# A change to a kernel

A Trainium2 kernel in raw Bass. Each change is traced through the code before it is run; then its result is given, and at the end why.

## The inputs

The reference program's inputs, by name, type and shape:

~~~text
x: float32 [8, 100, 512]
ctx_1024: float32 [8, 722, 512]
mask_BxS2_bk0: bool [8, 722]
L0_ffn_gate: float32 [512, 16]
L0_ffn_W1: float32 [16, 512, 1024]
L0_ffn_b1: float32 [16, 1024]
L0_ffn_W2: float32 [16, 1024, 512]
L0_ffn_b2: float32 [16, 512]
L1_xattn_ln_x_g: float32 [512]
L1_xattn_ln_x_b: float32 [512]
L1_xattn_ln_l_g: float32 [512]
L1_xattn_ln_l_b: float32 [512]
L1_xattn_q_gamma: float32 [64]
L1_xattn_k_gamma: float32 [64]
L1_xattn_W_q: float32 [512, 512]
L1_xattn_W_kv: float32 [512, 1024]
L1_xattn_W_out: float32 [512, 512]
L1_xattn_b_out: float32 [512]
L1_ffn_Wg: float32 [4, 512]
L1_ffn_bg: float32 [4]
L1_ffn_Wi: float32 [2048, 512]
L1_ffn_Wo: float32 [512, 2048]
L1_ffn_A: float32 [4, 4, 512]
L1_ffn_B: float32 [4, 2048, 4]
~~~

## The kernel

This version passes the check below. Parts that the changes do not touch are left out, as marked.

~~~python
import numpy as np
import concourse.bass as bass
from concourse import mybir
from contextlib import ExitStack
FP32 = mybir.dt.float32
BF16 = mybir.dt.bfloat16
I32 = mybir.dt.int32
U32 = mybir.dt.uint32
ALU = mybir.AluOpType
ACT = mybir.ActivationFunctionType
AX = mybir.AxisListType.X
B, S, D = 8, 100, 512
C = 722
P = 128
KD = D // P
CT = -(-C // P)
CR = [min(P, C - P * t) for t in range(CT)]
NB = P // B
BL = -(-C // NB)
SK = 2
ST = S + SK * (NB - 1)
BIG = 1e30
EPS = 1e-5
def allocator(nc, ctx):
    used = []
    def clear():
        nc.clear_and_free_semaphores(used)
        nc.all_engine_barrier()
    ctx.callback(clear)
    def sb(name, shape, dt=FP32):
        return ctx.enter_context(nc.sbuf_tensor(name, shape, dt))
    def pb(name, shape):
        n = 1
        for m in shape[1:]:
            n *= m
        bank = ctx.enter_context(nc.psum_tensor(name, [P, 512], FP32))[0:shape[0], 0:n]
        return bank if len(shape) == 2 else bank.rearrange("p (a b) -> p a b", b=shape[2])
    def sem(name):
        used.append(nc.alloc_semaphore(name))
        return used[-1]
    return sb, pb, sem
def make_linker(eng, sem):
    def link(ins):
        sem[1] += 1
        ins.then_inc(sem[0], 1)
        eng.wait_ge(sem[0], sem[1])
    return link
def distances(nc, io, res):
    ctx = ExitStack()
    with ctx:
# ... lines 51 to 75 left out
        TPT = 3
        block = ctx.enter_context(nc.Block())
        def store(sp, b):
            sp.wait_ge(ds_ok, b + 1)
            sp.dma_start(res["dist"][b, 0:P * (CT - 1), :].rearrange("(t p) j -> p t j", p=P),
                         ds[:, b % 2, 0:CT - 1, :]).then_inc(ds_out[b % 2], 16)
            sp.dma_start(res["dist"][b, P * (CT - 1):C, :], ds[0:CR[-1], b % 2, CT - 1, :]).then_inc(ds_out[b % 2], 16)
# ... lines 83 to 99 left out
        def _(pool):
            pool.memset(ident[:, :], 0.0).then_inc(id0, 1)
            pool.memset(ones[:, :], 1.0).then_inc(on, 1)
            pool.wait_ge(id0, 1)
            pool.affine_select(out=ident[:, :], in_=ident[:, :], compare_op=ALU.not_equal, fill=1.0, base=0,
                               pattern=[[-1, P]], channel_multiplier=1).then_inc(id1, 1)
# ... lines 106 to 145 left out
        def roots(act, b):
            act.wait_ge(rs_ok, b + 1)
            if b >= 2:
                act.wait_ge(ds_out[b % 2], 32 * (b // 2))
            act.activation(ds[:, b % 2, :, :], d2[:, b % 2, :, :], ACT.Sqrt).then_inc(ds_ok, 1)
# ... lines 151 to 199 left out
def warp(nc, io, res):
    ctx = ExitStack()
    with ctx:
# ... lines 203 to 217 left out
        CH = ST // 5
# ... lines 219 to 229 left out
        U = len(ph)
        block = ctx.enter_context(nc.Block())
        def turn_rows(eng, copy, k):
            eng.wait_ge(scanned, ST)
            for a in range(k, BL + 1, 3):
                copy(reach_up[:, BL - a, :], reach[:, a, :]).then_inc(turned, 1)
        def rows_out(eng, copy, k):
            eng.wait_ge(scanned_r, ST)
            for a in range(k, BL, 3):
                copy(path_down[:, a, :], path[:, BL - a, :]).then_inc(row_out, 1)
        @block.sync
        def _(sp):
            sp.wait_ge(c_set, 1)
            for k in range(NB):
                r = BL if k < NB - 1 else last_rows
                sp.dma_start(cost[k * B:(k + 1) * B, 0:r, SK * k:SK * k + S],
                             res["dist"][:, k * BL:k * BL + r, :]).then_inc(c_in, 16)
# ... lines 247 to 251 left out
            for k in range(NB):
                r = BL if k < NB - 1 else last_rows
                sp.dma_start(res["path"][:, k * BL:k * BL + r, :],
                             path_down[k * B:(k + 1) * B, 0:r, SK * k:SK * k + S]).then_inc(p_out, 16)
# ... lines 256 to 277 left out
        def _(act):
            for s in range(SK, ST):
                act.wait_ge(handed, s - SK + 1)
                act.activation(reach[:, 0, s + 1:s + 2], ph[(s - SK) % U][:, 0:1], ACT.Identity, bias=topcol[:, 0:1]).then_inc(topped, 1)
            turn_rows(act, act.copy, 2)
            rows_out(act, act.copy, 2)
        def col(a, d):
            return a.rearrange("p a o -> p (a o)") if d == 2 else a.rearrange("p m a o -> p m (a o)")
        def col2(a):
            return a.rearrange("p a o -> p o a").broadcast_to([P, 2, BL + 2])
        @block.tensor
        def _(pe):
            pe.wait_ge(k2_set, 5)
            def hand(s, u):
                pe.wait_ge(scanned, s + 1)
                pe.matmul(ph[u][:, 0:1], down[:, :], reach[:, BL, s + 1:s + 2], start=True, stop=True).then_inc(handed, 1)
            for s in range(ST - SK):
                hand(s, s % U)
            def hand_back(n, s, u):
                pe.wait_ge(scanned_r, n + 1)
                pe.matmul(ph[u][:, 0:1], up[:, :], path[:, BL + 1, s:s + 1], start=True, stop=True).then_inc(handed_r, 1)
            for n in range(ST - SK):
                hand_back(n, ST - 1 - n, n % U)
        @block.vector
        def _(dve):
# ... lines 303 to 307 left out
            def step(s, u):
                if s:
                    dve.wait_ge(scanned, s)
                dve.tensor_tensor(step_min[:, :], col(reach[:, 1:BL + 1, s:s + 1], 2),
                                  col(reach[:, 0:BL, s:s + 1], 2), ALU.min).then_inc(least, 1)
                if u is not None:
                    dve.wait_ge(topped, s - SK + 1)
                dve.wait_ge(least, s + 1)
                dve.tensor_tensor_scan(col(reach[:, 1:BL + 1, s + 1:s + 2], 2), step_min[:, :],
                                       col(cost[:, :, s:s + 1], 2), reach[:, 0, s + 1:s + 2],
                                       ALU.min, ALU.add).then_inc(scanned, 1)
# ... lines 319 to 340 left out
            def back(n, s, u):
                if n:
                    dve.wait_ge(scanned_r, n)
                    dve.tensor_tensor(flow[:, :, :], col(move[:, :, :, s + 1:s + 2], 3),
                                      col2(path[:, :, s + 1:s + 2]), ALU.mult).then_inc(flowed, 1)
                    dve.wait_ge(flowed, n)
                    dve.tensor_tensor(into[:, :], flow[:, 0, 1:BL + 2], flow[:, 1, 0:BL + 1], ALU.add).then_inc(summed, 1)
                    dve.wait_ge(summed, n)
                if u is not None:
                    dve.wait_ge(handed_r, n - SK + 1)
                dve.tensor_tensor_scan(col(path[:, 1:BL + 2, s:s + 1], 2), col(rise[:, 0:BL + 1, s:s + 1], 2), into[:, :],
                                       0.0 if u is None else ph[u][:, 0:1], ALU.mult, ALU.add).then_inc(scanned_r, 1)
            for n in range(SK):
                back(n, ST - 1 - n, None)
# ... lines 355 to 357 left out
E_N, H = 16, 1024
HJ = H // P
TOPK = 3
SLOT_TILES = B * S * TOPK // P + E_N
XT = B * S
def layernorm_stats(link, dve, src, stats, mv, n):
    for i in range(n):
        ins = dve.bn_stats(stats[:, i, :], src[:, i, :])
    link(ins)
    for i in range(n):
        ins = dve.bn_aggr(mv[:, i, :], stats[:, i, :])
    link(ins)
# ... lines 370 to 390 left out
        before = sb("before", [S, S])
# ... lines 392 to 408 left out
        def _(sp):
            sp.dma_start(gate_w[:, :, :], io["gate"].rearrange("(k p) e -> p k e", p=P)).then_inc(gate_in, 16)
            for b in range(B):
                sp.dma_start(pathb[:, b * CT:b * CT + CT - 1, :],
                             res["path"][b, 0:P * (CT - 1), :].rearrange("(t p) j -> p t j", p=P)).then_inc(path_in, 16)
                sp.dma_start(pathb[0:CR[-1], b * CT + CT - 1, :], res["path"][b, P * (CT - 1):C, :]).then_inc(path_in, 16)
# ... lines 415 to 455 left out
        def _(act):
            act.wait_ge(var_ok, 1)
            act.activation(rstd[:, :], rstd[:, :], ACT.Sqrt).then_inc(st_ok, 1)
            act.wait_ge(sub_ok, 1)
            act.activation(prob[:, :, :], logit[:, :, :], ACT.Exp).then_inc(exp_ok, 1)
# ... lines 461 to 529 left out
INNER, HEADS, DH = 512, 8, 64
KC = P
NK = KC + S
NKD = C + S
# ... lines 534 to 559 left out
    def load(sp):
        sp.wait_ge(m0, 1)
        for t in range(CT):
            sp.dma_start(mask8[0:CR[t], t, :], io["maskT"][t * P:t * P + CR[t], :]).then_inc(m_in, 16)
# ... lines 564 to 578 left out
    def gather(pool):
        pool.wait_ge(idx_ok, 1)
        for b in range(B):
            pool.indirect_dma_start(out=res["rows_k"][:, b, :], out_offset=None, in_=io["ctx"].rearrange("b c d -> (b c) d"),
                                    in_offset=bass.IndirectOffsetOnAxis(ap=idx[:, b:b + 1], axis=0)).then_inc(g_in, 16)
    def ranks(pe):
        pe.wait_ge(cs, 7)
        pe.wait_ge(kept_ok, 1)
        pe.matmul(prk[:, :], lower[:, :], kept[:, :, :].rearrange("p t b -> p (t b)"), start=True, stop=True).then_inc(rk_ok, 1)
        pe.matmul(ptk[:, :], onesb[:, :], kept[:, :, :].rearrange("p t b -> p (t b)"), start=True, stop=True).then_inc(rk_ok, 1)
    def choose(pe, b):
        pe.wait_ge(sel_ok, b + 1)
        if b >= 2:
            pe.wait_ge(idx_rd, b - 1)
        for t in range(CT):
            pe.matmul(pidx[b % 2][:, :], sel[b % 2][:, t, :], where[:, t, :], start=t == 0, stop=t == CT - 1)
        for t in range(CT):
            ins = pe.matmul(pfil[b % 2][:, :], onesb[:, :], sel[b % 2][:, t, :], start=t == 0, stop=t == CT - 1)
        ins.then_inc(idx_mm, 1)
    def root(act):
        act.wait_ge(vark, 1)
        act.activation(rstd[:, :], rstd[:, :], ACT.Sqrt).then_inc(sqk, 1)
    def read_index(dve, b):
        dve.wait_ge(idx_mm, b + 1)
        dve.tensor_copy(idxf[:, b:b + 1], pidx[b % 2][:, 0:1])
        dve.tensor_copy(t128[:, b:b + 1], pidx[b % 2][:, 1:2])
        dve.tensor_scalar(kbias[:, b, 0:KC], pfil[b % 2][0:S, :], -BIG, BIG, ALU.mult, ALU.add).then_inc(idx_rd, 1)
# ... lines 606 to 646 left out
    def free(act):
        act.wait_ge(idx_rd, B)
    return load, constants, gather, ranks, choose, root, rows, free
def experts(nc, io, res):
    ctx = ExitStack()
    with ctx:
# ... lines 653 to 661 left out
        NY = 8
        yk = sb("yk", [P, NY, D])
        NX = 4
        xg = [yk[:, u, :] for u in range(NX)]
        NH = 4
        banks = [pb(f"phid{i}", [P, D]) for i in range(NH)]
        ph = [bank[:, 0:P] for bank in banks]
        py = pb("py", [P, D])
# ... lines 670 to 677 left out
        TAIL = SLOT_TILES - SLOT_TILES % NX
        HEAD = 2 * B
        block = ctx.enter_context(nc.Block())
        first_tile = res["table"]
        def tiles_of(eng, e):
            a = eng.value_load(first_tile[0:1, bass.ds(e, 1)], min_val=0, max_val=SLOT_TILES - 1)
            b = eng.value_load(first_tile[0:1, bass.ds(e + 1, 1)], min_val=1, max_val=SLOT_TILES)
            return a, b
        @block.sync
        def _(sp):
            def load(e, u):
                sp.dma_start(W1[u][:, :, :], io["W1"][bass.ds(e, 1), :, :].rearrange("o (k p) h -> p (o k) h", p=P)).then_inc(w_in[u], 16)
                sp.dma_start(W2[u][:, :, :], io["W2"][bass.ds(e, 1), :, :].rearrange("o (j p) d -> p (o j) d", p=P)).then_inc(w_in[u], 16)
                sp.dma_start(b2[u][:, :], io["b2"][bass.ds(e, 1), :].broadcast_to([P, D])).then_inc(w_in[u], 16)
            def load_x(w, u, wait=True):
                if wait:
                    sp.wait_ge(xt_mm, w + (1 - NX))
                sp.dma_start(xg[u][:, :], res["xg"][bass.ds(w * P, P), :]).then_inc(xg_in[u], 16)
# ... lines 696 to 715 left out
            def turn(w, u, wait=True):
                pe.wait_ge(xg_in[u], NX * (w - u) + 16)
                if wait:
                    pe.wait_ge(xt_ok, w - 1)
                for k in range(KD):
                    ins = pe.transpose(ptx[u % 2][:, k * P:(k + 1) * P], xg[u][:, k * P:(k + 1) * P], ident[:, :])
                ins.then_inc(xt_mm, 1)
            turn(0, 0, False)
            turn(1, 1, False)
            ranks(pe)
            for b in range(B):
                if b:
                    turn(2 * b, 2 * b % NX)
                    turn(2 * b + 1, (2 * b + 1) % NX)
                choose(pe, b)
            with pe.Fori(HEAD, TAIL - 1, NX) as w:
                for u in range(NX):
                    turn(w + u, u)
            for w in range(TAIL, SLOT_TILES):
                turn(w, w % NX)
            with pe.Fori(0, E_N - 1, 2) as e:
                for u in range(2):
                    t0, t1 = tiles_of(pe, e + u)
                    with pe.Fori(t0, t1) as w:
                        pe.wait_ge(w_in[u], 24 * e + 48)
                        pe.wait_ge(xt_ok, w + 1)
                        for j in range(HJ + 2):
                            if j < HJ:
                                pe.wait_ge(relu_ok, 8 * w + j + 1)
                                for k in range(KD):
                                    ins = pe.matmul(ph[j % NH][:, :], W1[u][:, k, j * P:(j + 1) * P],
                                                    xgT[:, bass.ds(w, 1), k * P:(k + 1) * P].rearrange("p o t -> p (o t)"), start=k == 0, stop=k == KD - 1)
                                ins.then_inc(h_mm, 1)
                            if j >= 2:
                                if j == 2:
                                    pe.wait_ge(y_ok, w + 1)
                                pe.wait_ge(relu_ok, 8 * w + j - 2 + 1 + NH)
                                ins = pe.matmul(py[:, :], hT[:, j - 2, :], W2[u][:, j - 2, :], start=j == 2, stop=j == HJ + 1)
                        ins.then_inc(y_mm, 1)
        @block.scalar
        def _(act):
            def keep(w, u):
                act.wait_ge(xt_mm, w + 1)
                act.copy(xgT[:, bass.ds(w, 1), :].rearrange("p o t -> p (o t)"), ptx[u][:, :]).then_inc(xt_ok, 1)
            with act.Fori(0, SLOT_TILES - 1, 2) as w:
                for u in range(2):
                    keep(w + u, u)
            root(act)
            act.wait_ge(b1_in, 16)
            free(act)
            act.memzero(hT[:, 0, :]).then_inc(relu_ok, NH)
            with act.Fori(0, E_N - 1, 2) as e:
                for u in range(2):
                    t0, t1 = tiles_of(act, e + u)
                    with act.Fori(t0, t1) as w:
                        for j in range(HJ):
                            act.wait_ge(h_mm, 8 * w + j + 1)
                            act.activation(hT[:, j, :], ph[j % NH][:, :], ACT.Relu,
                                           bias=b1[:, bass.ds((e + u) * HJ + j, 1)]).then_inc(relu_ok, 1)
        @block.vector
        def _(dve):
            dve.sem_inc(y_ok, 1)
            keep_all(dve, make_linker(dve, res["dve_chain"]))
            with dve.Fori(0, E_N - 1, 2) as e:
                for u in range(2):
                    t0, t1 = tiles_of(dve, e + u)
                    with dve.Fori(t0, t1) as w:
                        dve.wait_ge(w_in[u], 24 * e + 48)
                        dve.wait_ge(y_mm, w + 1)
                        dve.wait_ge(y_free, w + 1)
                        dve.tensor_tensor(y[:, :], py[:, :], b2[u][:, :], ALU.add).then_inc(y_ok, 1)
            for i in range(TOPK * B):
                b, k = i // TOPK, i % TOPK
                dve.wait_ge(yk_in[i % NY], 16 * (i // NY + 1))
                if k:
                    dve.wait_ge(added, i)
                dve.scalar_tensor_tensor(x_sb[:, b, :], yk[0:S, i % NY, :], res["gates"][:, k, b:b + 1], x_sb[:, b, :],
                                         ALU.mult, ALU.add).then_inc(added, 1)
        @block.gpsimd
        def _(pool):
            constants(pool)
            gather_kept(pool)
            last = pool.value_load(first_tile[0:1, E_N:E_N + 1], min_val=E_N, max_val=SLOT_TILES)
            pool.sem_inc(y_free, 1)
            with pool.Fori(0, last) as w:
                pool.wait_ge(y_ok, w + 2)
                pool.dma_start(res["yg"][bass.ds(w * P, P), :], y[:, :]).then_inc(y_out, 16)
                pool.wait_ge(y_out, 16 * w + 16)
                pool.sem_inc(y_free, 1)
            for i in range(TOPK * B):
                b, k = i // TOPK, i % TOPK
                if i >= NY:
                    pool.wait_ge(added, i - NY + 1)
                pool.indirect_dma_start(out=yk[0:S, i % NY, :], out_offset=None, in_=res["yg"],
                                        in_offset=bass.IndirectOffsetOnAxis(ap=res["slots"][:, k * B + b:k * B + b + 1], axis=0)).then_inc(yk_in[i % NY], 16)
def attend(nc, io, res):
    ctx = ExitStack()
    with ctx:
        sb, pb, sem = allocator(nc, ctx)
        x_sb, ident, rows, lat = res["x"], res["ident"], res["rows_k"], res["lat"]
        Wq, Wkv, Wo = res["Wq"], res["Wkv"], res["Wo"]
        vec, qk_scale, bout = res["vec"], res["qk_scale"], res["bout"]
        stats, mv, rstd = sb("stats_e", [S, B, 6]), sb("mv_e", [S, B, 2]), sb("rstd_e", [S, B])
        st_g, st_l = sb("st_g", [P, D]), sb("st_l", [S, D])
        kb = [sb(f"kb{u}", [S, NK]) for u in range(2)]
        lnT = sb("lnT", [P, KD, NK])
        qkn = sb("qkn", [P, 3, D])
        NR = [S, S, P]
        sq = sb("sq", [P, D])
        ssq = sb("ssq", [P, 3, HEADS])
        half = sb("half", [P, HEADS])
        rn = sb("rn", [P, 3, HEADS])
        v = [sb(f"v{u}", [P, 2, D]) for u in range(2)]
        kT = [sb(f"kT{u}", [P, KD, NK]) for u in range(2)]
        qT = [sb(f"qT{u}", [P, KD, S]) for u in range(2)]
        sc = [sb(f"sc{i}", [S, NK]) for i in range(2)]
        pr = [sb(f"pr{i}", [S, NK]) for i in range(2)]
        prT = [sb(f"prT{i}", [P, 2, S]) for i in range(2)]
        least = [sb(f"least{u}", [S, HEADS]) for u in range(2)]
        total = [sb(f"total{u}", [S, HEADS]) for u in range(2)]
        rtot = sb("rtot", [S, HEADS])
        took = sem("took")
        o = sb("o", [S, D])
        oT = sb("oT", [P, KD, S])
        att = res["att"]
        bt = pb("bt", [P, D])
        bk = [pb(f"bk{i}", [P, D]) for i in range(2)]
        bs = [pb(f"bs{i}", [S, NK]) for i in range(2)]
        bp = [pb(f"bp{i}", [P, 2 * S]) for i in range(2)]
        bo = pb("bo", [S, D])
        w_in = res["attn_in"]
        var_ok, root_ok = sem("var_e"), sem("root_e")
        (staged, t_mm, t_free, k_mm, sq_ok, ss_ok, pow_ok, unit_ok, s_mm, least_ok, exp_ok, p_mm, pv_mm, o_ok, setup) = (
            sem(n) for n in ("staged", "t_mm", "t_free", "k_mm", "sq_ok", "ss_ok", "pow_ok", "unit_ok", "s_mm", "least_ok",
                             "exp_oke", "p_mm", "pv_mm", "o_ok", "setup"))
        k_free = [sem(f"k_free{i}") for i in range(2)]
        pt_ok = [sem("pt_oke0"), sem("pt_oke1")]
        ln_ok, sums, rt_ok = sem("ln_ok"), sem("sums"), sem("rt_ok")
        gammas = sb("gammas", [P, 2])
        block = ctx.enter_context(nc.Block())
        LAT = KC
        def rows_T(pe, n, idx):
            src, r = ((st_g, P), (st_l, S))[idx]
            pe.wait_ge(staged, n + 1)
            if not (isinstance(n, int) and n == 0 and idx == 0):
                pe.wait_ge(t_free, 6 * n + idx)
            for k in range(KD):
                ins = pe.transpose(bt[:, k * P:k * P + r], src[:, k * P:(k + 1) * P], ident[0:r, 0:r])
            ins.then_inc(t_mm, 1)
        def product(pe, n, idx):
            c0, c1 = (LAT, NK) if idx in (0, 1, 3) else (0, KC)
            w = Wq[:, :, :] if idx == 0 else Wkv[:, :, 0:D] if idx in (1, 2) else Wkv[:, :, D:2 * D]
            pe.wait_ge(t_free, 6 * n + 2)
            if not (isinstance(n, int) and n == 0 and idx < 2):
                pe.wait_ge(k_free[idx % 2], 3 * n + idx // 2)
            for k in range(KD):
                ins = pe.matmul(bk[idx % 2][0:c1 - c0, :], lnT[:, k, c0:c1], w[:, k, :], start=k == 0, stop=k == KD - 1)
            ins.then_inc(k_mm, 2 if isinstance(n, int) and n == 0 and idx == 4 else 1)
        def unit_T(pe, n, i):
            r = NR[i]
            pe.wait_ge(unit_ok, 3 * n + i + 1)
            pe.wait_ge(t_free, 6 * n + 2 + i)
            for k in range(KD):
                ins = pe.transpose(bt[:, k * P:k * P + r], qkn[0:r, i, k * P:(k + 1) * P], ident[0:r, 0:r])
            ins.then_inc(t_mm, 2 if isinstance(n, int) and n == 0 and i == 2 else 1)
        def scores(pe, b, u, h):
            pe.wait_ge(least_ok, 8 * b + h + 1)
            lo = DH * (h % 2)
            pe.matmul(bs[h % 2][:, :], qT[u][lo:lo + DH, h // 2, :], kT[u][lo:lo + DH, h // 2, :], start=True, stop=True).then_inc(s_mm, 1)
        def probs_T(pe, b, h):
            pe.wait_ge(exp_ok, 8 * b + h + 3)
            pe.wait_ge(pt_ok[h % 2], 4 * b + h // 2 + 1)
            pe.transpose(bp[h % 2][:, 0:S], pr[h % 2][:, 0:KC], ident[0:S, 0:S])
            pe.transpose(bp[h % 2][0:S, S:2 * S], pr[h % 2][:, KC:NK], ident[0:S, 0:S]).then_inc(p_mm, 1)
        def values(pe, b, u, h):
            pe.wait_ge(pt_ok[h % 2], 4 * b + h // 2 + 2)
            pe.matmul(bo[:, h * DH:(h + 1) * DH], prT[h % 2][:, 0, :], v[u][:, 0, h * DH:(h + 1) * DH], start=True, stop=False)
            pe.matmul(bo[:, h * DH:(h + 1) * DH], prT[h % 2][0:S, 1, :], v[u][0:S, 1, h * DH:(h + 1) * DH], start=False, stop=True).then_inc(pv_mm, 1)
        @block.tensor
        def _(pe):
            def prepare(n, i):
                if i < 2:
                    rows_T(pe, n, i)
                elif i < 7:
                    product(pe, n, i - 2)
                else:
                    unit_T(pe, n, i - 7)
            def sums_T(b, last):
                pe.wait_ge(o_ok, b + 2)
                pe.wait_ge(t_free, 6 * b + (6 if last else 11))
                for k in range(KD):
                    ins = pe.transpose(bt[:, k * P:k * P + S], o[:, k * P:(k + 1) * P], ident[0:S, 0:S])
                ins.then_inc(t_mm, 1)
            def project(b, last):
                pe.wait_ge(t_free, 6 * b + (7 if last else 12))
                pe.wait_ge(k_free[1], 3 * b + (3 if last else 5))
                for k in range(KD):
                    ins = pe.matmul(bk[1][0:S, :], oT[:, k, :], Wo[:, k, :], start=k == 0, stop=k == KD - 1)
                ins.then_inc(k_mm, 1)
            def batch(b, u, first, last):
                pe.wait_ge(t_free, 6 * b + 5)
                scores(pe, b, u, 0)
                scores(pe, b, u, 1)
                if not first:
                    sums_T(b - 1, False)
                for h in range(HEADS):
                    if not last:
                        prepare(b + 1, h)
                    if h == 0 and not first:
                        project(b - 1, False)
                    probs_T(pe, b, h)
                    if h + 2 < HEADS:
                        scores(pe, b, u, h + 2)
                    if h == 0:
                        pe.wait_ge(k_free[1], 3 * b + 2)
                        pe.wait_ge(k_free[0], 3 * b + 3)
                        pe.wait_ge(o_ok, b + 1)
                    if h >= 1:
                        values(pe, b, u, h - 1)
                values(pe, b, u, HEADS - 1)
                if not last:
                    prepare(b + 1, 8)
                    prepare(b + 1, 9)
            pe.wait_ge(w_in, 48)
            pe.sem_inc(p_mm, 2)
            pe.sem_inc(pv_mm, 2)
            for i in range(10):
                prepare(0, i)
            batch(0, 0, True, False)
            with pe.Fori(1, B - 2, 2) as b:
                for u in range(2):
                    batch(b + u, 1 - u, False, False)
            batch(B - 1, 1, False, True)
            sums_T(B - 1, True)
            project(B - 1, True)
        @block.sync
        def _(sp):
            sp.dma_start(vec[:, :, :], io["vec"]).then_inc(res["vec_in"], 16)
            sp.dma_start(gammas[:, :], io["gammas"]).then_inc(res["vec_in"], 16)
            sp.dma_start(bout[:, :], io["bout"].rearrange("(o d) -> o d", o=1).broadcast_to([S, D])).then_inc(res["vec_in"], 16)
            sp.dma_start(Wq[:, :, :], io["Wq"].rearrange("(k p) n -> p k n", p=P)).then_inc(w_in, 16)
            sp.dma_start(Wkv[:, :, :], io["Wkv"].rearrange("(k p) n -> p k n", p=P)).then_inc(w_in, 16)
            sp.dma_start(Wo[:, :, :], io["Wout"].rearrange("(k p) n -> p k n", p=P)).then_inc(w_in, 16)
        @block.gpsimd
        def _(pool):
            def stage(n, u):
                if not (isinstance(n, int) and n == 0):
                    pool.wait_ge(t_mm, 6 * n - 4)
                    pool.wait_ge(least_ok, 8 * n - 6)
                pool.tensor_copy(st_g[:, :], rows[:, bass.ds(n, 1), :].rearrange("p o d -> p (o d)"))
                pool.tensor_copy(st_l[:, :], lat[:, bass.ds(n, 1), :].rearrange("p o d -> p (o d)"))
                pool.tensor_copy(kb[u][:, :], res["kbias"][:, bass.ds(n, 1), :].rearrange("p o d -> p (o d)")).then_inc(staged, 1)
            def norms(n):
                for i in range(3):
                    r = NR[i]
                    pool.wait_ge(k_free[i % 2], 3 * n + 1 + i // 2)
                    if not (isinstance(n, int) and n == 0 and i == 0):
                        pool.wait_ge(ss_ok, 3 * n + i)
                    pool.tensor_tensor(sq[0:r, :], qkn[0:r, i, :], qkn[0:r, i, :], ALU.mult).then_inc(sq_ok, 1)
                    pool.wait_ge(ss_ok, 3 * n + i + 1)
                    pool.tensor_tensor(rn[0:r, i, :], ssq[0:r, i, :], half[0:r, :], ALU.pow).then_inc(pow_ok, 1)
            pool.memset(half[:, :], -0.5).then_inc(setup, 1)
            pool.wait_ge(setup, 1)
            pool.wait_ge(ln_ok, 1)
            stage(0, 0)
            norms(0)
            with pool.Fori(1, B - 2, 2) as n:
                for u in range(2):
                    stage(n + u, 1 - u)
                    norms(n + u)
            stage(B - 1, 1)
            norms(B - 1)
        @block.scalar
        def _(act):
            def soft(b, u, h):
                act.wait_ge(least_ok, 8 * b + h + 3)
                act.wait_ge(p_mm, 8 * b + h + 1)
                act.activation(pr[h % 2][:, :], sc[h % 2][:, :], ACT.Exp, bias=least[u][:, h:h + 1], scale=-1.0,
                               accum_out=total[u][:, h:h + 1]).then_inc(exp_ok, 1)
            def keep_probs(b, h):
                act.wait_ge(p_mm, 8 * b + h + 3)
                act.wait_ge(pv_mm, 8 * b + h + 1)
                act.activation(prT[1][:, 0, :], bp[1][:, 0:S], ACT.Copy)
                act.activation(prT[1][0:S, 1, :], bp[1][0:S, S:2 * S], ACT.Copy).then_inc(pt_ok[1], 1)
            def prepare(n, u, i):
                first = isinstance(n, int) and n == 0
                if i == 1:
                    act.wait_ge(t_mm, 6 * n + 2)
                    for k in range(KD):
                        ins = act.activation(lnT[:, k, LAT:NK], bt[:, k * P:k * P + S], ACT.Identity,
                                             scale=vec[:, 2, k:k + 1], bias=vec[:, 3, k:k + 1])
                    ins.then_inc(t_free, 1)
                if i == 2:
                    act.wait_ge(k_mm, 6 * n + 1)
                    act.activation(qkn[0:S, 0, :], bk[0][0:S, :], ACT.Copy).then_inc(k_free[0], 1)
                if i == 4:
                    act.wait_ge(k_mm, 6 * n + 3)
                    act.activation(qkn[:, 2, :], bk[0][:, :], ACT.Copy).then_inc(k_free[0], 1)
                if i == 5:
                    act.wait_ge(k_mm, 6 * n + 4)
                    act.activation(v[u][0:S, 1, :], bk[1][0:S, :], ACT.Copy).then_inc(k_free[1], 2 if first else 1)
                if i == 6:
                    act.wait_ge(k_mm, 6 * n + 5)
                    act.activation(v[u][:, 0, :], bk[0][:, :], ACT.Copy).then_inc(k_free[0], 1)
                if i == 7:
                    act.wait_ge(t_mm, 6 * n + 3)
                    act.activation(qT[u][:, :, :], bt[:, :].rearrange("p (k s) -> p k s", k=KD)[:, :, 0:S], ACT.Copy,
                                   scale=qk_scale[:, 0:1]).then_inc(t_free, 1)
                if i == 9:
                    act.wait_ge(t_mm, 6 * n + 5)
                    act.activation(kT[u][:, :, 0:KC], bt[:, :].rearrange("p (k s) -> p k s", k=KD), ACT.Copy).then_inc(t_free, 2 if first else 1)
            def batch(b, u, first, last):
                soft(b, u, 0)
                for h in range(HEADS):
                    if h + 1 < HEADS:
                        soft(b, u, h + 1)
                    if not last:
                        prepare(b + 1, 1 - u, h)
                    if h % 2:
                        keep_probs(b, h)
                if not last:
                    prepare(b + 1, 1 - u, 9)
            act.wait_ge(var_ok, 1)
            act.activation(rstd[:, :], rstd[:, :], ACT.Sqrt).then_inc(root_ok, 1)
            act.wait_ge(var_ok, 2)
            act.activation(rstd[:, :], rstd[:, :], ACT.Sqrt).then_inc(root_ok, 1)
            act.wait_ge(w_in, 48)
            act.wait_ge(res["vec_in"], 48)
            act.wait_ge(res["vec_ok"], 1)
            act.sem_inc(exp_ok, 2)
            act.sem_inc(pt_ok[1], 1)
            for i in range(10):
                prepare(0, 0, i)
            batch(0, 0, True, False)
            with act.Fori(1, B - 2, 2) as b:
                for u in range(2):
                    batch(b + u, 1 - u, False, False)
            batch(B - 1, 1, False, True)
        @block.vector
        def _(dve):
            link = make_linker(dve, res["dve_chain"])
            def reduce(n, i):
                r = NR[i]
                dve.wait_ge(sq_ok, 3 * n + i + 1)
                dve.tensor_reduce(ssq[0:r, i, :], sq[0:r, :].rearrange("p (h d) -> p h d", d=DH), AX, ALU.add).then_inc(sums, 1)
                dve.wait_ge(sums, 3 * n + i + 1)
                dve.tensor_scalar(ssq[0:r, i, :], ssq[0:r, i, :], 1.0 / DH, 1e-16, ALU.mult, ALU.max).then_inc(ss_ok, 1)
            def unit(n, i):
                r = NR[i]
                dve.wait_ge(pow_ok, 3 * n + i + 1)
                q = qkn[0:r, i, :].rearrange("p (h d) -> p h d", d=DH)
                dve.tensor_tensor(q, q, rn[0:r, i, :].unsqueeze(2).broadcast_to([r, HEADS, DH]), ALU.mult).then_inc(unit_ok, 1)
            def prepare(n, u, i):
                if i == 0:
                    dve.wait_ge(t_mm, 6 * n + 1)
                    for k in range(KD):
                        ins = dve.tensor_scalar(lnT[:, k, 0:KC], bt[:, k * P:(k + 1) * P], vec[:, 0, k:k + 1], vec[:, 1, k:k + 1],
                                                ALU.mult, ALU.add)
                    ins.then_inc(t_free, 1)
                if i == 3:
                    dve.wait_ge(k_mm, 6 * n + 2)
                    dve.tensor_copy(qkn[0:S, 1, :], bk[1][0:S, :]).then_inc(k_free[1], 1)
                    reduce(n, 0)
                if i == 4:
                    unit(n, 0)
                    reduce(n, 1)
                if i == 5:
                    unit(n, 1)
                    reduce(n, 2)
                if i == 6:
                    unit(n, 2)
                if i == 8:
                    dve.wait_ge(t_mm, 6 * n + 4)
                    dve.tensor_copy(kT[u][:, :, LAT:NK], bt[:, :].rearrange("p (k s) -> p k s", k=KD)[:, :, 0:S]).then_inc(t_free, 1)
            def lowest(b, u, h):
                dve.wait_ge(s_mm, 8 * b + h + 1)
                dve.wait_ge(exp_ok, 8 * b + h + 1)
                dve.sem_inc(took, 1)
                dve.tensor_tensor_reduce(out=sc[h % 2][:, :], in0=bs[h % 2][:, :], in1=kb[u][:, :], scale=1.0, scalar=3e38,
                                         op0=ALU.add, op1=ALU.min, accum_out=least[u][:, h:h + 1]).then_inc(least_ok, 1)
            def keep_probs(b, h):
                dve.wait_ge(p_mm, 8 * b + h + 3)
                dve.wait_ge(pv_mm, 8 * b + h + 1)
                dve.tensor_copy(prT[0][:, 0, :], bp[0][:, 0:S])
                dve.tensor_copy(prT[0][0:S, 1, :], bp[0][0:S, S:2 * S]).then_inc(pt_ok[0], 1)
            def sums_over(b, u):
                dve.wait_ge(exp_ok, 8 * b + 10)
                dve.reciprocal(rtot[:, :], total[u][:, :]).then_inc(rt_ok, 1)
                dve.wait_ge(rt_ok, b + 1)
                dve.wait_ge(pv_mm, 8 * b + 10)
                dve.wait_ge(t_mm, 6 * b + 6)
                dve.tensor_tensor(o[:, :].rearrange("p (h d) -> p h d", d=DH), bo[:, :].rearrange("p (h d) -> p h d", d=DH),
                                  rtot[:, :].unsqueeze(2).broadcast_to([S, HEADS, DH]), ALU.mult).then_inc(o_ok, 1)
            def sums_kept(b, last):
                dve.wait_ge(t_mm, 6 * b + (7 if last else 12))
                dve.tensor_copy(oT[:, :, :], bt[:, :].rearrange("p (k s) -> p k s", k=KD)[:, :, 0:S]).then_inc(t_free, 1)
            def add_bias(b, last):
                dve.wait_ge(k_mm, 6 * b + (7 if last else 12))
                dve.tensor_tensor(att[:, bass.ds(b, 1), :].rearrange("p o d -> p (o d)"), bk[1][0:S, :], bout[:, :], ALU.add).then_inc(k_free[1], 1)
            def batch(b, u, first, last):
                lowest(b, u, 0)
                if not first:
                    sums_over(b - 1, 1 - u)
                for h in range(HEADS):
                    if h + 1 < HEADS:
                        lowest(b, u, h + 1)
                    if h == 0 and not first:
                        sums_kept(b - 1, False)
                    if not last:
                        prepare(b + 1, 1 - u, h)
                    if h == 0 and not first:
                        add_bias(b - 1, False)
                    if h % 2 == 0:
                        keep_probs(b, h)
                if not last:
                    prepare(b + 1, 1 - u, 8)
            for i in range(2):
                src = x_sb if i == 0 else lat
                layernorm_stats(link, dve, src, stats, mv, B)
                dve.tensor_scalar(rstd[:, :], mv[:, :, 1], EPS, None, ALU.add).then_inc(var_ok, 1)
                dve.wait_ge(root_ok, i + 1)
                link(dve.reciprocal(rstd[:, :], rstd[:, :]))
                for b in range(B):
                    ins = dve.tensor_scalar(lat[:, b, :], src[:, b, :], mv[:, b, 0:1], rstd[:, b:b + 1], ALU.subtract, ALU.mult)
                link(ins)
            dve.sem_inc(ln_ok, 1)
            dve.wait_ge(res["vec_in"], 48)
            dve.scalar_tensor_tensor(qk_scale[:, :], gammas[:, 0:1], -DH ** -0.5, gammas[:, 1:2], ALU.mult, ALU.mult).then_inc(res["vec_ok"], 1)
            dve.sem_inc(least_ok, 2)
            dve.sem_inc(pt_ok[0], 1)
            dve.sem_inc(o_ok, 1)
            for i in range(10):
                prepare(0, 0, i)
            batch(0, 0, True, False)
            with dve.Fori(1, B - 2, 2) as b:
                for u in range(2):
                    batch(b + u, 1 - u, False, False)
            batch(B - 1, 1, False, True)
            sums_over(B - 1, 1)
            sums_kept(B - 1, True)
            add_bias(B - 1, True)
def attend_full(nc, io, res):
    NT = CT + 1
    KR = CR + [S]
    STEPS = NT + 2 * NT + 1 + NT + 1 + 3 * HEADS + 2
    HALF = NKD // 2
    FIRST_T = 512 // S
    ctx = ExitStack()
    with ctx:
        sb, pb, sem = allocator(nc, ctx)
        ident, lat = res["ident"], res["lat"]
        Wq, Wkv, Wo = res["Wq"], res["Wkv"], res["Wo"]
        vec, qk_scale, bout, att = res["vec"], res["qk_scale"], res["bout"], res["att"]
        stats, mv, rstd = sb("stats_d", [P, CT, 6]), sb("mv_d", [P, CT, 2]), sb("rstd_d", [P, CT])
        rows = sb("rows_d", [P, NT, D])
        vals = sb("vals_d", [P, NT, D])
        q = sb("q_d", [S, D])
        lnT = sb("lnT_d", [P, KD, NKD])
        qT = sb("qT_d", [P, KD, S])
        mask8 = sb("mask8_d", [S, C], mybir.dt.uint8)
        bias = sb("bias_d", [S, NKD])
        ssq, rn, half = sb("ssq_d", [P, HEADS]), sb("rn_d", [P, HEADS]), sb("half_d", [P, HEADS])
        sc, pr = sb("sc_d", [S, NKD]), sb("pr_d", [S, NKD])
        prT = sb("prT_d", [P, NT, S])
        low, least, total, rtot = sb("low_d", [S, 2]), sb("least_d", [S, 1]), sb("total_d", [S, HEADS]), sb("rtot_d", [S, HEADS])
        took = sem("took_d")
        o, oT = sb("o_d", [S, D]), sb("oT_d", [P, KD, S])
        bt, b0, b1, p0, p1, bo = (pb(n, [P, 512]) for n in ("bt_d", "b0_d", "b1_d", "p0_d", "p1_d", "bo_d"))
        d_in, batch_done, pe_turn, dve_turn, ask_act, act_did, ask_pool, pool_did, hset = (sem(n) for n in (
            "d_in", "batch_done", "pe_turn", "dve_turn", "ask_act", "act_did", "ask_pool", "pool_did", "hset"))
        block = ctx.enter_context(nc.Block())
        cols = [P * t for t in range(CT)] + [C]
        def each_full(eng, body):
            with eng.Fori(0, B) as b:
                f = eng.value_load(res["flag"][0:1, bass.ds(b, 1)], min_val=0, max_val=1)
                r = eng.value_load(res["runs"][0:1, bass.ds(b, 1)], min_val=0, max_val=B - 1)
                with eng.If(f == 1):
                    body(b, r)
        @block.sync
        def _(sp):
            def body(b, r):
                sp.wait_ge(batch_done, r + 1)
                sp.dma_start(rows[:, 0:CT - 1, :], io["ctx"][bass.ds(b, 1), 0:P * (CT - 1), :].rearrange("o (t p) d -> p (o t) d", p=P)).then_inc(d_in, 16)
                sp.dma_start(rows[0:CR[-1], CT - 1, :], io["ctx"][bass.ds(b, 1), P * (CT - 1):C, :].rearrange("o p d -> (o p) d")).then_inc(d_in, 16)
                sp.dma_start(mask8[:, :], io["mask"][bass.ds(b, 1), :].broadcast_to([S, C])).then_inc(d_in, 16)
            each_full(sp, body)
        @block.tensor
        def _(pe):
            def body(b, r):
                n = [0]
                def turn(work):
                    n[0] += 1
                    pe.wait_ge(dve_turn, STEPS * r + n[0])
                    work().then_inc(pe_turn, 1)
                def turned(dst, src, rr):
                    def work():
                        for k in range(KD):
                            ins = pe.transpose(dst[:, k * P:k * P + rr], src[:, k * P:(k + 1) * P], ident[0:rr, 0:rr])
                        return ins
                    return work
                def times(dst, lhs, w):
                    def work():
                        for k in range(KD):
                            ins = pe.matmul(dst, lhs(k), w[:, k, :], start=k == 0, stop=k == KD - 1)
                        return ins
                    return work
                for t in range(NT):
                    turn(turned(bt, rows[0:KR[t], t, :], KR[t]))
                for t in range(NT):
                    for w in (Wkv[:, :, 0:D], Wkv[:, :, D:2 * D]):
                        turn(times(b0[0:KR[t], :], lambda k: lnT[:, k, cols[t]:cols[t] + KR[t]], w))
                turn(times(b0[0:S, :], lambda k: lnT[:, k, C:NKD], Wq))
                for t in range(NT):
                    turn(turned(bt, rows[0:KR[t], t, :], KR[t]))
                turn(turned(bt, q[:, :], S))
                for h in range(HEADS):
                    lo, c, hd = DH * (h % 2), h // 2, slice(h * DH, (h + 1) * DH)
                    def scores():
                        pe.matmul(b0[0:S, 0:HALF], qT[lo:lo + DH, c, :], lnT[lo:lo + DH, c, 0:HALF], start=True, stop=True)
                        return pe.matmul(b1[0:S, 0:HALF], qT[lo:lo + DH, c, :], lnT[lo:lo + DH, c, HALF:NKD], start=True, stop=True)
                    def probs():
                        for t in range(NT):
                            dst, k = (p0, t) if t < FIRST_T else (p1, t - FIRST_T)
                            ins = pe.transpose(dst[0:KR[t], k * S:(k + 1) * S], pr[:, cols[t]:cols[t] + KR[t]], ident[0:S, 0:S])
                        return ins
                    def sums():
                        for t in range(NT):
                            ins = pe.matmul(bo[0:S, hd], prT[0:KR[t], t, :], vals[0:KR[t], t, hd], start=t == 0, stop=t == NT - 1)
                        return ins
                    turn(scores)
                    turn(probs)
                    turn(sums)
                turn(turned(bt, o[:, :], S))
                turn(times(b0[0:S, :], lambda k: oT[:, k, :], Wo))
                assert n[0] == STEPS
            each_full(pe, body)
        @block.scalar
        def _(act):
            def body(b, r):
                act.wait_ge(ask_act, (HEADS + 1) * r + 1)
                act.activation(rstd[:, :], rstd[:, :], ACT.Sqrt).then_inc(act_did, 1)
                for h in range(HEADS):
                    act.wait_ge(ask_act, (HEADS + 1) * r + h + 2)
                    act.activation(pr[:, :], sc[:, :], ACT.Exp, bias=least[:, 0:1], scale=-1.0, accum_out=total[:, h:h + 1]).then_inc(act_did, 1)
            each_full(act, body)
        @block.gpsimd
        def _(pool):
            pool.memset(half[:, :], -0.5).then_inc(hset, 1)
            pool.wait_ge(hset, 1)
            def body(b, r):
                for t in range(NT + 1):
                    n = KR[t] if t < NT else S
                    pool.wait_ge(ask_pool, (NT + 1) * r + t + 1)
                    pool.tensor_tensor(rn[0:n, :], ssq[0:n, :], half[0:n, :], ALU.pow).then_inc(pool_did, 1)
            each_full(pool, body)
        @block.vector
        def _(dve):
            dve.memset(rows[:, CT - 1, :], 0.0)
            dve.memset(rstd[:, :], 1.0)
            dve.drain()
            dve.sem_inc(batch_done, 1)
            def body(b, r):
                n, a, g = [0], [0], [0]
                def give():
                    dve.drain().then_inc(dve_turn, 1)
                def take():
                    n[0] += 1
                    dve.wait_ge(pe_turn, STEPS * r + n[0])
                    dve.sem_inc(took, 1)
                def ask(who, s_ask, s_did, per, count):
                    dve.drain().then_inc(s_ask, 1)
                    count[0] += 1
                    dve.wait_ge(s_did, per * r + count[0])
                    dve.sem_inc(took, 1)
                dve.wait_ge(d_in, 48 * r + 48)
                for t in range(CT):
                    dve.bn_stats(stats[0:CR[t], t, :], rows[0:CR[t], t, :])
                dve.drain()
                for t in range(CT):
                    dve.bn_aggr(mv[0:CR[t], t, :], stats[0:CR[t], t, :])
                dve.drain()
                for t in range(CT):
                    dve.tensor_scalar(rstd[0:CR[t], t:t + 1], mv[0:CR[t], t, 1:2], EPS, None, ALU.add)
                ask(None, ask_act, act_did, HEADS + 1, a)
                dve.reciprocal(rstd[:, :], rstd[:, :])
                dve.drain()
                for t in range(CT):
                    dve.tensor_scalar(rows[0:CR[t], t, :], rows[0:CR[t], t, :], mv[0:CR[t], t, 0:1], rstd[0:CR[t], t:t + 1], ALU.subtract, ALU.mult)
                dve.tensor_copy(rows[0:S, CT, :], lat[:, bass.ds(b, 1), :].rearrange("p o d -> p (o d)"))
                dve.tensor_copy(bias[:, 0:C], mask8[:, :])
                dve.drain()
# ... lines 1307 to 1309 left out
                for t in range(NT):
                    take()
                    i = 0 if t < CT else 2
                    for k in range(KD):
                        dve.tensor_scalar(lnT[:, k, cols[t]:cols[t] + KR[t]], bt[:, k * P:k * P + KR[t]], vec[:, i, k:k + 1],
                                          vec[:, i + 1, k:k + 1], ALU.mult, ALU.add)
                    give()
                def unit(x, rr):
                    xh = x.rearrange("p (h d) -> p h d", d=DH)
                    dve.tensor_tensor(sc[0:S, 0:D] if rr == S else prT[0:rr, 0:6, :].rearrange("p t s -> p (t s)")[:, 0:D], x, x, ALU.mult)
                    sq = (sc[0:S, 0:D] if rr == S else prT[0:rr, 0:6, :].rearrange("p t s -> p (t s)")[:, 0:D]).rearrange("p (h d) -> p h d", d=DH)
                    dve.drain()
                    dve.tensor_reduce(ssq[0:rr, :], sq, AX, ALU.add)
                    dve.drain()
                    dve.tensor_scalar(ssq[0:rr, :], ssq[0:rr, :], 1.0 / DH, 1e-16, ALU.mult, ALU.max)
                    ask(None, ask_pool, pool_did, NT + 1, g)
                    dve.tensor_tensor(xh, xh, rn[0:rr, :].unsqueeze(2).broadcast_to([rr, HEADS, DH]), ALU.mult)
# ... lines 1327 to 1347 left out
                for h in range(HEADS):
# ... lines 1349 to 1357 left out
                    for t in range(NT):
                        src, k = (p0, t) if t < FIRST_T else (p1, t - FIRST_T)
                        dve.tensor_copy(prT[0:KR[t], t, :], src[0:KR[t], k * S:(k + 1) * S])
                    give()
# ... lines 1362 to 1379 left out
F, E_L, R_L = 2048, 4, 4
FJ = F // P
ER = E_L * R_L
def feed_forward(nc, io, res):
    ctx = ExitStack()
    with ctx:
# ... lines 1386 to 1408 left out
        NBK = 3
# ... lines 1410 to 1419 left out
        def _(sp):
            sp.dma_start(WgA[:, :, :], io["WgA"].rearrange("(k p) e -> p k e", p=P)).then_inc(w_in, 16)
            sp.dma_start(bg[:, :], io["bg"].rearrange("(o e) -> o e", o=1).broadcast_to([S, E_L])).then_inc(w_in, 16)
            for i in range(2):
                sp.dma_start(Bt[32 * i:32 * i + ER, :], io["Bt"]).then_inc(w_in, 16)
            sp.dma_start(Wi[:, :, :], io["WiT"].rearrange("(k p) f -> p k f", p=P)).then_inc(wi_in, 16)
            sp.dma_start(WoT[:, :, :], io["WoT"].rearrange("(j p) d -> p j d", p=P)).then_inc(wo_in, 16)
            for b in range(B):
                sp.wait_ge(acc_rd, b + 1)
                sp.dma_start(io["out"][b], x_sb[:, b, :]).then_inc(out_s, 16)
            sp.wait_ge(out_s, 16 * B)
        @block.gpsimd
        def _(pool):
            pool.iota(iota_e[:, :], pattern=[[1, E_L]], base=0, channel_multiplier=0,
                      allow_small_or_imprecise_dtypes=True).then_inc(cs, 1)
            pool.memset(low[:, :, :], 0.0).then_inc(cs, 1)
            pool.memset(score[:, :, :], -1.0).then_inc(cs, 1)
            for i in range(2 * FJ):
                pool.wait_ge(read2, i + 1)
                if i >= 3:
                    pool.wait_ge(acc_mm, i - 2)
                pool.tensor_tensor(hs[i % 3][:, :], h1[i % 2][:, :], h2[i % 2][:, :], ALU.add).then_inc(hs_ok, 1)
        @block.scalar
        def _(act):
            act.wait_ge(var_ok, 1)
            act.activation(rstd[:, :], rstd[:, :], ACT.Sqrt).then_inc(root_ok, 1)
            act.wait_ge(sub_ok, 1)
            act.activation(score[:, :, 0:E_L], score[:, :, 0:E_L], ACT.Exp).then_inc(exp_ok, 1)
# ... lines 1448 to 1476 left out
            def base(i):
                g, f = i // FJ, i % FJ
                if i >= NBK:
                    pe.wait_ge(read2, i - NBK + 1)
                for k in range(KD):
                    pe.matmul(bank[i % NBK][:, 0:NT4], Wi[:, k, f * P:(f + 1) * P], xT[:, k, g * NT4:(g + 1) * NT4], start=k == 0, stop=False)
                pe.matmul(bank[i % NBK][:, 0:NT4], Bt[0:ER, f * P:(f + 1) * P], lowT[0:ER, g * NT4:(g + 1) * NT4], start=False, stop=True).then_inc(base_mm, 1)
            def second(i):
                g, f = i // FJ, i % FJ
                pe.wait_ge(read1, i + 1)
                pe.matmul(bank[i % NBK][:, 0:NT4], Bt[32:32 + ER, f * P:(f + 1) * P], lowT[32:32 + ER, g * NT4:(g + 1) * NT4],
                          start=False, stop=True, skip_group_check=True).then_inc(d_mm, 1)
            def down(i):
                g, f = i // FJ, i % FJ
                pe.wait_ge(hs_ok, i + 1)
                if g and f == 0:
                    pe.wait_ge(acc_rd, 4)
                for j in range(4):
                    ins = pe.matmul(acc[j][0:S, :], hs[i % 3][:, j * S:(j + 1) * S], WoT[:, f, :], start=f == 0, stop=f == FJ - 1)
                ins.then_inc(acc_mm, 1)
# ... lines 1497 to 1561 left out
            def weigh(i, k):
                g = i // FJ
                dve.wait_ge((base_mm, d_mm)[k], i + 1)
                if i >= 2:
                    dve.wait_ge(hs_ok, i - 1)
                dve.scalar_tensor_tensor((h1, h2)[k][i % 2][:, :], bank[i % NBK][:, 0:NT4], 0.0, wb[k][:, g * NT4:(g + 1) * NT4],
                                         ALU.max, ALU.mult).then_inc((read1, read2)[k], 1)
            def finish(g):
                dve.wait_ge(acc_mm, FJ * (g + 1))
                for j in range(4):
                    dve.tensor_tensor(x_sb[:, 4 * g + j, :], x_sb[:, 4 * g + j, :], acc[j][0:S, :], ALU.add).then_inc(acc_rd, 1)
# ... lines 1573 to 1581 left out
def build(nc, io, scratch):
    ctx = ExitStack()
    with ctx:
# ... lines 1585 to 1596 left out
        with ExitStack() as rows:
            res["ctx_rows"] = rows.enter_context(nc.sbuf_tensor("ctx_rows", [P, B * CT, D], FP32))
# ... lines 1599 to 1604 left out
        with ExitStack() as attn:
            def at(name, shape):
                return attn.enter_context(nc.sbuf_tensor(name, shape, FP32))
# ... lines 1608 to 1613 left out
def kernel(**inputs):
# ... lines 1615 to 1637 left out
    io = {n: nc.dram_tensor("in_" + n, a.shape, _mybir.dt.from_np(a.dtype), kind="ExternalInput").ap() for n, a in arrays.items()}
    io["out"] = nc.dram_tensor("out", (8, 100, 512), FP32, kind="ExternalOutput").ap()
    sc = {"dist": nc.dram_tensor("dist", (8, 722, 100), FP32, kind="Internal").ap(),
          "xg": nc.dram_tensor("xg", (SLOT_TILES * P, D), FP32, kind="Internal").ap(),
          "yg": nc.dram_tensor("yg", (SLOT_TILES * P, D), FP32, kind="Internal").ap(),
          "path": nc.dram_tensor("path", (8, 722, 100), BF16, kind="Internal").ap()}
# ... lines 1644 to 1647 left out
~~~

## The check

Each version is built for the chip and then run in the instruction-level simulator with its race detector on. The run must end, and the outputs must be finite and agree with the reference within bounds. A version can fail by a data race, a semaphore race, a deadlock, NaN or inf, wrong values, a read of memory that it has not written, or a refusal by the build. The simulator fills memory that was never written with NaN and refuses most reads of bytes that still belong to an earlier tile.

## Change 1, to the kernel above

~~~diff
--- before.py
+++ after.py
@@ -896,10 +896,10 @@
             def prepare(n, i):
                 if i < 2:
                     rows_T(pe, n, i)
-                elif i < 7:
-                    product(pe, n, i - 2)
+                elif i in (5, 7, 9):
+                    unit_T(pe, n, (i - 5) // 2)
                 else:
-                    unit_T(pe, n, i - 7)
+                    product(pe, n, i - 2 if i < 5 else i // 2)
             def sums_T(b, last):
                 pe.wait_ge(o_ok, b + 2)
                 pe.wait_ge(t_free, 6 * b + (6 if last else 11))
@@ -1011,13 +1011,13 @@
                 if i == 4:
                     act.wait_ge(k_mm, 6 * n + 3)
                     act.activation(qkn[:, 2, :], bk[0][:, :], ACT.Copy).then_inc(k_free[0], 1)
-                if i == 5:
+                if i == 6:
                     act.wait_ge(k_mm, 6 * n + 4)
                     act.activation(v[u][0:S, 1, :], bk[1][0:S, :], ACT.Copy).then_inc(k_free[1], 2 if first else 1)
-                if i == 6:
+                if i == 8:
                     act.wait_ge(k_mm, 6 * n + 5)
                     act.activation(v[u][:, 0, :], bk[0][:, :], ACT.Copy).then_inc(k_free[0], 1)
-                if i == 7:
+                if i == 5:
                     act.wait_ge(t_mm, 6 * n + 3)
                     act.activation(qT[u][:, :, :], bt[:, :].rearrange("p (k s) -> p k s", k=KD)[:, :, 0:S], ACT.Copy,
                                    scale=qk_scale[:, 0:1]).then_inc(t_free, 1)
@@ -1034,6 +1034,7 @@
                     if h % 2:
                         keep_probs(b, h)
                 if not last:
+                    prepare(b + 1, 1 - u, 8)
                     prepare(b + 1, 1 - u, 9)
             act.wait_ge(var_ok, 1)
             act.activation(rstd[:, :], rstd[:, :], ACT.Sqrt).then_inc(root_ok, 1)
@@ -1084,7 +1085,7 @@
                     reduce(n, 2)
                 if i == 6:
                     unit(n, 2)
-                if i == 8:
+                if i == 7:
                     dve.wait_ge(t_mm, 6 * n + 4)
                     dve.tensor_copy(kT[u][:, :, LAT:NK], bt[:, :].rearrange("p (k s) -> p k s", k=KD)[:, :, 0:S]).then_inc(t_free, 1)
             def lowest(b, u, h):
@@ -1127,8 +1128,6 @@
                         add_bias(b - 1, False)
                     if h % 2 == 0:
                         keep_probs(b, h)
-                if not last:
-                    prepare(b + 1, 1 - u, 8)
             for i in range(2):
                 src = x_sb if i == 0 else lat
                 layernorm_stats(link, dve, src, stats, mv, B)
~~~

### Trace

1. Hunks, in order.
- PE `prepare`: slots 5, 7, 9 become `unit_T` 0, 1, 2. Slots 6 and 8 become `product(3)` and `product(4)`, from `i - 2 if i < 5 else i // 2`. Touches `bt`, `bk`, `k_mm`, `t_mm`.
- ACT `prepare`: the `v` latent copy moves 5→6, the `v` row copy 6→8, the `qT` copy 7→5.
- ACT `batch`: the tail gains slot 8 ahead of slot 9.
- DVE `prepare`: the latent `kT` copy moves 8→7.
- DVE `batch`: the tail call for slot 8 goes.

2. Is every piece run once per n? PE slots 0–9 give rows 0, 1; products 0, 1, 2; unit 0; product 3; unit 1; product 4; unit 2. PE runs 0–7 in the h loop, then 8 and 9. ACT runs 0–7, 8, 9. DVE's highest used slot is now 7, reached at h=7, so the removed tail call would be empty. The start-up loops run `range(10)`. Nothing is lost or doubled.

3. Do the counts still name the right producers? `k_mm` still sees products 0–4 in order: n=0 gives 1, 2, 3, 4, then 6; n=1 gives 7–11; `project(0)` gives 12, matching `6 * b + 12`. `t_mm` still sees rows 0, 1 and units 0, 1, 2: n=0 gives 1–4, then 6; n=1 gives 7, 8, (sums come later) 9, 10, 11; `sums_T(0)` gives 12. The order within each semaphore is unchanged; only their interleaving differs.

4. Can mixed-engine increments of `t_free` or `k_free[1]` swap? `unit_T(1)` waits `t_free` 6n+3, so ACT's `qT` copy precedes DVE's copy; `unit_T(2)` waits 6n+4, so DVE precedes ACT. For `k_free[1]`, product 3 waits 3n+1 (DVE's copy) before ACT can free it, and `project` waits `3 * b + 5` before `add_bias`. For the last batch, 3 + 14 + 7 = 24 = `3 * 7 + 3`. Each next increment depends on the previous one.

5. Does start-up stall? PE slot 5 needs `unit_ok` 1, from DVE slot 4, which needs Pool's pow, fed by products 0 and 1 at slots 2 and 3. DVE slot 4 also reduces i=1, needing `sq_ok` 2, which depends on `k_free[1]` 1 and `ss_ok` 1, both from slot 3. DVE slot 5's `reduce(n, 2)` needs ACT slot 4 and product 2, issued at PE slot 4 ahead of unit 0. PE slot 7 needs `unit_ok` 2 (DVE slot 5) and `t_free` 3 (ACT slot 5). Slots 8 and 9 need only earlier work: `k_free[0]` 2, `unit_ok` 3, `t_free` 4.

6. Does a middle batch, b=1, n=2, stall? At h=5 PE waits `unit_ok` 7. DVE reaches that at h=4 after `lowest(5)`, which needs `s_mm` 14, and `scores(5)` was issued at PE h=3; its `exp_ok` 14 is soft 3, at ACT h=2. ACT h=5 first does soft(6), needing `p_mm` 15, probabilities 0–4 from PE h=4, then waits `t_mm` 15, unit 0. PE's `probs_T(5)` needs `exp_ok` 16, issued by ACT at h=4. At h=7 PE needs `unit_ok` 8 from DVE h=5; DVE slot 7 waits `t_mm` 16, issued there. DVE has no `lowest` or `keep_probs` left to give in that batch. ACT's `keep_probs(7)` feeds `values(7)`; PE then issues product 4, and ACT's new tail slot waits `k_mm` 17. No wait points forward in a circle.

7. Is `lnT` overwritten while the later product 4 reads it? DVE next writes columns 0:KC after `dve.wait_ge(t_mm, 6 * n + 1)` for the next n, from `rows_T`, issued on PE after product 4. The Trainium skill's TensorE page says matmuls start and complete in program order, and a transpose is a matmul there; that increment therefore follows the read. ACT's latent columns wait one transpose later.

8. Are the PSUM banks free? Product 3 writes `bk[1]` after `k_free[1]` 3n+1; product 4 writes `bk[0]` after `k_free[0]` 3n+2. Each unit waits for the preceding `bt` reader. The products and transposes that now alternate use different banks, so no open accumulation group is cleared.

9. What of `qT` written two slots earlier, into the buffer batch b-1 used? By then ACT has run soft for batch b, whose `least_ok` comes from DVE waiting on `s_mm` beyond all scores of b-1. `kT` latent is covered by DVE's own `s_mm` wait. `v` at slots 6 and 8 follows `keep_probs(b, 1)`, whose `pv_mm` 8b+2 counts all earlier values. Readers of the new `v` wait `k_free[1]` 3b+2 and `k_free[0]` 3b+3 at h=0; `scores` follow `t_free` 6b+5.

10. `qkn` reuse: ACT has waited on units 0 and 2 and DVE on unit 1 before rewriting rows 0, 2 and 1. The last batch prepares nothing and its totals stand.

11. No fault was found. The riskiest change is product 4 reading `lnT` after unit 1; the next `rows_T` count in `t_mm` closes it. The forecast is a pass.

Verdict before the run: it passes the check (chance of passing: 94 in 100).

### Result

The version passed the check.

## Why change 1 passed

A near version deadlocked:

~~~text
DeadlockException: Deadlock detected!
simulate(): machine quiescent with 9 timeline(s) still parked — deadlock:
  Core 0: ACT waits for PE, PE waits for ACT.
  The program has branches, so an instruction said to be still to come may never run.
  Core 0: ACT is stuck at I-6358 (Activation, kernel.py:1005): t_mm (Sem109) is 13 and must be >= 14. PE I-5573 (Matmult, kernel.py:907) adds 1 on each pass of its loop, and PE is stuck in that loop at I-5617; 13 more instructions would add to it.
[cut]
~~~

From that version to this one:

~~~diff
--- before.py
+++ after.py
@@ -1035,4 +1035,5 @@
                         keep_probs(b, h)
                 if not last:
+                    prepare(b + 1, 1 - u, 8)
                     prepare(b + 1, 1 - u, 9)
             act.wait_ge(var_ok, 1)
~~~

The rule comes from the code: each wait counts increments, so every batch must give `k_free[0]` all the copies that its `wait_ge` lines count. The change puts the row copy of `v` in ACT slot 8. The ACT head loop ends at slot 7, and the old tail called only slot 9. The line that keeps the count right is the added `prepare(b + 1, 1 - u, 8)`.

Without it, start-up's `range(10)` still brings `k_free[0]` to 3 (slots 2, 4, 8). Batch 0 then prepares n=1 with slots 2 and 4 only, so the count stops at 5. In batch 1, at h=0, PE waits `pe.wait_ge(k_free[0], 3 * b + 3)`, which is 6. By then `rows_T(2, 0)` has brought `t_mm` to 13. `rows_T(2, 1)` comes at h=1, behind that wait. ACT reaches slot 1 for n=2 and waits `6 * n + 2` = 14.

The message shows exactly this: `t_mm` is 13 and must be >= 14, ACT waits for PE and PE for ACT. It does not name PE's wait; the `k_free[0]` wait is the likely one by the count. With the line, `k_free[0]` reaches 6 and PE goes on.

The trace in hindsight. Step 2 decided it: "ACT runs 0–7, 8, 9" finds slot 8 called in the tail as well as at start-up. Step 6 has the matching wait, `k_mm` 17 for n=2, and step 9 names the reader's `k_free[0]` 3b+3, the count that fell short in the near version. Step 11 names the later `lnT` read as riskiest; the near run shows that the tail call carries the forward progress. The clean result settles the circular-wait doubts of steps 5 and 6 for this run. For a chip, the `lnT` order still rests on TensorE's program-order completion and the `t_mm` wait.

To carry over. When a step moves to another slot of a software pipeline spread over engines, check that each engine's loop and tail still call that slot in every batch, and recount the semaphore that it feeds at the next batch's first wait; a start-up loop that covers all slots hides the omission for one round.
